# A change to a kernel

A Trainium2 kernel in raw Bass. Each change is traced through the code before it is run; then its result is given, and at the end why.

## The inputs

From the reference program:

~~~python
kernel_name = 'mk_gnn_preln_d4_gnn_r16_56ef97'
~~~

The reference program's inputs, by name, type and shape:

~~~text
x: float32 [3125, 128]
src: int32 [100000]
dst: int32 [100000]
edge_weight: float32 [100000]
L0_gnn_W_msg: float32 [2, 256, 256]
L0_gnn_b_msg: float32 [2, 256]
L0_gnn_W_ih: float32 [2, 384, 256]
L0_gnn_W_hh: float32 [2, 384, 128]
L0_gnn_b_ih: float32 [2, 384]
L0_gnn_b_hh: float32 [2, 384]
L1_gnn_W: float32 [128, 128]
L1_gnn_b: float32 [128]
L2_gnn_W_src: float32 [128, 128]
L2_gnn_b_src: float32 [128]
L2_gnn_W_dst: float32 [128, 128]
L2_gnn_b_dst: float32 [128]
L2_gnn_W_v: float32 [128, 128]
L2_gnn_b_v: float32 [128]
L3_gnn_W1: float32 [128, 128]
L3_gnn_b1: float32 [128]
L3_gnn_W_self: float32 [128, 128]
L3_gnn_W_neigh: float32 [128, 128]
L3_gnn_b_sage: float32 [128]
L3_gnn_W2: float32 [128, 128]
L3_gnn_b2: float32 [128]
~~~

## The kernel

This version passes the check below. Parts that the changes do not touch are left out, as marked.

~~~python
import concourse.bass as bass
from concourse import mybir
from contextlib import ExitStack
N = 3125
E = 100000
P = 128
F = 128
NBR = -(-N // P)
NB = 28
NG = NB // 4
TAIL = N - (NBR - 1) * P
TILE = 128
# ... lines 13 to 22 left out
EPS = 1e-5
# ... lines 24 to 27 left out
NCH = 7
# ... lines 29 to 32 left out
ORDER = [6, 0, 1, 2, 3, 4, 5]
FIRST = [0, 1, 2, 3, 4, 5, 6]
AEV = [2, 1, 3, 4, 5, 6, 7]
# ... lines 36 to 43 left out
def build(nc, a, out):
    f32, bf16, i32 = mybir.dt.float32, mybir.dt.bfloat16, mybir.dt.int32
    ALU, ACT, AX = mybir.AluOpType, mybir.ActivationFunctionType, mybir.AxisListType
    ctx = ExitStack()
    with ctx:
        def sb(name, shape, dt=f32):
            return ctx.enter_context(nc.sbuf_tensor(name, shape, dt))
        def sem(name):
            return ctx.enter_context(nc.semaphore(name))
# ... lines 53 to 65 left out
        X = sb("X", [P, NBR, F])
        AH = sb("AH", [P, NBR, 2 * F])
        A = AH[:, :, 0:F]
        H = AH[:, :, F:2 * F]
        V = sb("V", [P, NB, F])
        HTx = sb("HTx", [P, NB * P + 1])
        HT = HTx[:, 0:NB * P]
        AT = V[:, :, :].rearrange("p b c -> p (b c)")
        VT = sb("VT", [P, NB * P])
        NWB = 29
        WT = sb("WT", [P, NWB, P])
        WD = sb("WD", [P, 5, P])
# ... lines 78 to 81 left out
        bcol = sb("bcol", [P, 2])
        b1bc = sb("b1bc", [P, F])
# ... lines 84 to 107 left out
        cum = sb("cum", [P, NB])
        last_i = sb("last_i", [P, NB], i32)
        deg = sb("deg", [P, NB])
        has = sb("has", [P, NB])
        invdeg = sb("invdeg", [P, NB])
        wlast = sb("wlast", [P, NB])
        dis = sb("dis", [P, NB])
        tmpn = sb("tmpn", [P, NB])
        mean = sb("mean", [P, NB])
        rstd = sb("rstd", [P, NB])
# ... lines 118 to 121 left out
        split3 = sb("split3", [P, NBR, F], bf16)
# ... lines 123 to 162 left out
        split1, split2 = halves[:, :, 0:F], halves[:, :, F:2 * F]
# ... lines 164 to 173 left out
        resid = big[:, 0:NBR * F].rearrange("p (b f) -> p b f", f=F)
        onehot = m2.bitcast(bf16).rearrange("p (s k c) -> p s k c", s=2, c=CW)
        degb = big[:, 0:NBR * P]
# ... lines 177 to 187 left out
        PS = ctx.enter_context(nc.psum_tensor("PS", [P, 8, 512], f32))
# ... lines 189 to 205 left out
        fsem = [sem(f"fsem{j}") for j in range(NCH)]
# ... lines 207 to 222 left out
        lasts = sem("lasts")
        vtd = sem("vtd")
        wsumst = sem("wsumst")
        disv = sem("disv")
# ... lines 227 to 233 left out
        wg = sem("wg")
        sq = sem("sq")
        h_ready = sem("h_ready")
        lnv = sem("lnv")
        lns = sem("lns")
        nstep = sem("nstep")
        tr = sem("tr")
        tre = sem("tre")
        agg = [sem(f"agg{g}") for g in range(NG)]
        tabst = sem("tabst")
        attst = [sem(f"attst{q}") for q in range(2)]
        mm = sem("mm")
        mev = sem("mev")
        gr = sem("gr")
        gact = sem("gact")
        gdve = sem("gdve")
        osem = sem("osem")
# ... lines 251 to 285 left out
        tdone = sem("tdone")
# ... lines 287 to 291 left out
        aev = sem("aev")
        xev = sem("xev")
        xtr = sem("xtr")
# ... lines 295 to 300 stand in the diff
        SUM = [0, 1, 2, 4]
        BQ, B2 = 0, 384
        SZ = NBR * P * CW
        adj_v = adj_d[0:ADJ, :].rearrange("(j r c) u -> j r c u", j=NCH, c=CW)
        def KB(g):
            return min(4, NBR - 4 * g)
        @block.sync
        def _(sp):
# ... lines 309 to 314 left out
            def fill(j):
                sp.dma_start(adj_d[j * SZ:(j + 1) * SZ, :].rearrange("(p k c) u -> p k (c u)", p=P, c=CW),
                             rb[:, 0:2 * CW].unsqueeze(1).to_broadcast([P, NBR, 2 * CW])).then_inc(fsem[j], 16)
            sp.wait_ge(zeroed, 1)
            fill(ORDER[0])
            for k, j in enumerate(ORDER):
# ... lines 321 to 331 left out
                sp.sem_inc(filled, 1)
            for k in range(4):
                sp.dma_start(run_z[:, k * 29:(k + 1) * 29, :], rb[:, 0:896].unsqueeze(1).to_broadcast([P, 29, 896])).then_inc(runz, 16)
# ... lines 335 to 350 left out
            def unzip_pass():
# ... lines 352 to 361 left out
                        cnt_store(q)
                        q += 1
                while q < NQ:
# ... lines 365 to 371 stand in the diff
                        sp.wait_ge(gdve, 4 * NG)
                    if n >= 8:
                        sp.wait_ge(tdone, n - 7)
                    j, b = ORDER[n // NBR], n % NBR
# ... lines 376 to 412 left out
            for g in range(NG):
                sp.wait_ge(mev, MEV_L2 + g + 1)
                sp.dma_start(tab_sv[g * 512:g * 512 + KB(g) * P, :].rearrange("(k p) f -> p k f", p=P), EV[:, g % 2, 0:KB(g), :]).then_inc(attst[g % 2], 16)
                sp.dma_start(tab_d[g * 512:g * 512 + KB(g) * P, :].rearrange("(k p) f -> p k f", p=P), V[:, 4 * g:4 * g + KB(g), :]).then_inc(tabst, 16)
            sp.wait_ge(zsc, 16 * NBR)
            sp.wait_ge(tfg, 16 * EB)
            at_tiles = run_d[0:NC * CE, :].rearrange("(t e) f -> t (e f)", e=TILE)[:, 0:F]
            nf = NC * CT // P
            for b in range(nf):
                sp.dma_start(at_tiles[b * P:(b + 1) * P, :], TF[:, b, :]).then_inc(zt, 16)
# ... lines 423 to 429 stand in the diff
            sp.dma_start(out[(NBR - 1) * P:N, :], X[0:TAIL, NBR - 1, :]).then_inc(zsem, 16)
            sp.wait_ge(zsem, 32)
        @block.gpsimd
        def _(pool):
# ... lines 434 to 455 left out
            def scatter():
# ... lines 457 to 461 left out
                for g in range(NSG + 1):
                    if g < NSG:
                        pool.wait_ge(filled, pool.value_load(gate_i[0:1, g:g + 1], min_val=1, max_val=NCH))
                        pool.sem_inc(opened, 1)
# ... lines 466 to 473 left out
                    if g >= 2:
                        landed(1, g - 2)
                        pool.sem_inc(gdn, 1)
                landed(1, NSG - 1)
                pool.sem_inc(gdn, 1)
            def last_sums():
                pool.wait_ge(lasts, 1)
# ... lines 481 to 483 left out
            def att_pass():
                for j in range(NBR):
                    if j % 4 == 0:
                        pool.wait_ge(mev, MEV_L2 + j // 4 + 1)
                    pool.indirect_dma_start(run_d, bass.IndirectOffsetOnAxis(ap=head_i[:, j:j + 1], axis=0), V[:, j, :], None).then_inc(zsc, 16)
                pool.wait_ge(tabst, 16 * NG)
                for b in range(EB):
                    rows_of(TF[:, b, :], tab_d, tfirst_i[:, b:b + 1], tfg)
                for q in range(2):
                    pool.wait_ge(attst[q], 16 * ((NG + 1 - q) // 2))
# ... lines 494 to 511 left out
        def _(pe):
            def turn4(bank, blocks):
                for k, b in enumerate(blocks):
                    last = nc.tensor.transpose(PS[:, bank, k * P:(k + 1) * P], b, ident[:, :])
                return last
            state = {"tr": 0}
            def turn_nodes(src):
                for g in range(NG):
                    turn_group(src, g)
            def turn_group(src, g):
                n = state["tr"]
                if n >= 2:
                    pe.wait_ge(tre, n - 1)
                turn4(4 + n % 2, [src(4 * g + k) for k in range(KB(g))]).then_inc(tr, 1)
                state["tr"] += 1
# ... lines 527 to 541 left out
            def merge():
# ... lines 543 to 551 left out
                def sums(j):
# ... lines 553 to 557 left out
                    for w in range(n):
                        o = PS[:, 2 + 4 * (j % 2), 8 * w:8 * w + 8]
                        A, B = w4[:, 2 * (4 * j + w), :], w4[:, 2 * (4 * j + w) + 1, :]
# ... lines 561 to 577 left out
            pe.wait_ge(tre, state["tr"])
# ... lines 579 to 612 left out
            pe.wait_ge(h_ready, 1)
            pe.wait_ge(hsr, 1)
            turn_nodes(lambda b: H[:, b, :])
            def first_pass():
                pe.wait_ge(summed, NP)
                pe.wait_ge(bgd, 2)
                pe.wait_ge(tre, state["tr"])
                for ci in range(NCH):
                    s = ci % 2
                    if ci >= 2:
                        pe.wait_ge(aev0, ci - 1)
                    for b in range(NBR):
                        q = ci * len(GRP) + b // 4
                        pe.wait_ge(cvt, ci * NBR + b + 1)
# ... lines 627 to 634 left out
                turn4(5, [xdeg[:, k * P:(k + 1) * P] for k in range(4)]).then_inc(xtr, 1)
# ... lines 636 to 646 left out
                pe.wait_ge(fadd, NCH)
# ... lines 648 to 650 left out
                pe.wait_ge(aev0, NCH)
            def prefix():
                pe.wait_ge(gdve, 2 * (NG - 2) + 1)
                nc.tensor.matmul(PS[:, 7, 0:NBR], tri[:, :], deg[:, 0:NBR], start=True, stop=True)
                nc.tensor.matmul(PS[:, 7, 32:32 + NBR], ones[:, :], deg[:, 0:NBR], start=True, stop=True).then_inc(pfx, 1)
            def dense_pass(d, tile, after):
                f = {"n": 0}
                def fold(bank, w):
                    s = f["n"] % 2
                    f["n"] += 1
                    pe.wait_ge(xrd, d + 1)
                    pe.wait_ge(ohd, NCH * d + f["n"])
                    for k in range(4):
                        for m in range(3):
                            last = nc.tensor.matmul(PS[:, bank, 0:w], xsp[:, m, k, :], onehot[:, s, k, 0:w], start=False, stop=k == 3 and m == 2, skip_group_check=True)
                    last.then_inc(acc, 1)
                for ci, j in enumerate(ORDER):
                    bank = 6 if ci == 0 else 4 + ci % 2
                    if ci >= 3:
                        pe.wait_ge(aev, NCH * (d - 1) + AEV[ci - 2])
                    for b in range(NBR):
# ... lines 672 to 677 stand in the diff
                    if ci == 1:
                        fold(6, P)
                    if ci >= 1:
                        after(ORDER[ci - 1])
                after(ORDER[-1])
# ... lines 683 to 688 stand in the diff
                    for k, h in enumerate((split1, split2, split3)):
                        last = nc.tensor.matmul(o, h[:, b, :], rhs, start=b == 0 and k == 0, stop=b == NBR - 1 and k == 2, skip_group_check=True)
                    if b == sum(GRP[b // 4]) - 1:
                        last.then_inc(gdone, 1)
                return tile
            def weights(ci, b, o):
                n = ci * NBR + b
                pe.wait_ge(wld[n % 8], 16 * (n // 8 + 1))
                last = nc.tensor.matmul(o, V[:, b, :], wslot[n % 8][:, :, 0], start=b == 0, stop=b == NBR - 1, skip_group_check=True)
                last.then_inc(tdone, 1)
            def att_pass():
# ... lines 700 to 714 left out
                def values(h, c, young):
# ... lines 716 to 718 left out
                    turn4(6 + q, [G[:, h, k, F:2 * F] for k in range(CT)]).then_inc(gv, 1)
                def turn_back(q, c, young):
# ... lines 721 to 724 left out
                    turn4(3, [DN[:, q, k * P:(k + 1) * P] for k in range(CT)]).then_inc(back, 1)
# ... lines 726 to 743 left out
                body(0, True, False)
                with nc.Fori(1, IT - 1, engines=(pe.engine,), head_slot={pe.engine: 0}) as i:
                    body(i, False, False)
# ... lines 747 to 753 stand in the diff
                    pe.wait_ge(h_ready, 2)
                    turn_nodes(lambda b: H[:, b, :])
# ... lines 756 to 762 stand in the diff
                        pe.wait_ge(gdve, 2 * free - 1)
                    if r == 0:
                        pe.wait_ge(dmd, g + 1)
                        if g == 1:
                            pe.wait_ge(degd, 1)
                    b0 = 0 if r else 4 * (g % 2)
                    for k in range(KB(g)):
                        n = slice(g * 512 + k * P, g * 512 + (k + 1) * P)
                        nc.tensor.matmul(PS[:, b0 + k, :], dm[:, n], bg[:, r, :], start=True, stop=False)
                        nc.tensor.matmul(PS[:, b0 + k, 0:256], HT[:, n], hh[:, 0:2, :], start=False, stop=False)
                        nc.tensor.matmul(PS[:, b0 + k, 384:512], HT[:, n], hh[:, 2, :], start=False, stop=False)
                        nc.tensor.matmul(PS[:, b0 + k, 0:384], VT[:, n], US[:, r, 1, :], start=False, stop=False)
                        last = nc.tensor.matmul(PS[:, b0 + k, 0:384], AT[:, n], US[:, r, 0, :], start=False, stop=True)
                    last.then_inc(gr, 1)
                    st["gr"] += 1
                if r == 0:
                    first_pass()
                    for g in range(NG):
# ... lines 781 to 792 stand in the diff
                        if st["mm"]:
                            pe.wait_ge(mev, st["mm"])
                    elif g >= 2:
                        pe.wait_ge(mev, st["mm"] - 1)
                    groups(g).then_inc(mm, 1)
                    st["mm"] += 1
            def xw(g):
# ... lines 800 to 812 stand in the diff
                for k in range(KB(g)):
                    o = PS[:, 4 * (g % 2) + k, 0:384]
                    nc.tensor.matmul(o, HT[:, g * 512 + k * P:g * 512 + (k + 1) * P], WT[:, 26:29, :], start=True, stop=False)
                    last = nc.tensor.matmul(o, onesb[0:96, :], bq3[:, 0:384], start=False, stop=True)
                return last
# ... lines 818 to 830 stand in the diff
                if n >= 2:
                    pe.wait_ge(scl, n - 1)
                for k in range(KB(g)):
                    b = 4 * g + k
                    last = nc.tensor.matmul(PS[:, n % 2, k * P:(k + 1) * P], invdeg[:, b:b + 1].to_broadcast([P, P]), ident[:, :], start=True, stop=True)
                last.then_inc(inv, 1)
                st["inv"] += 1
            dense_pass(3, counts(3, 1), scale)
            pe.wait_ge(scl, NG)
# ... lines 840 to 843 left out
            product(hidden)
            pe.wait_ge(mev, st["mm"])
            def last_product(g):
                for k in range(KB(g)):
                    nc.tensor.matmul(PS[:, 6 + g % 2, k * P:(k + 1) * P], HT[:, g * 512 + k * P:g * 512 + (k + 1) * P], WD[:, 4, :], start=True, stop=False)
                    last = nc.tensor.matmul(PS[:, 6 + g % 2, k * P:(k + 1) * P], onesb[0:96, :], bq3[:, 384:512], start=False, stop=True)
                return last
# ... lines 851 to 857 stand in the diff
                    act.wait_ge(tr, n + 1)
                    nc.scalar.activation(d, PS[:, 4 + n % 2, 0:d.free_size()], ACT.Copy).then_inc(tre, 1)
                    state["tr"] += 1
            def groups(t):
                return [t[:, g * 512:g * 512 + KB(g) * P] for g in range(NG)]
            wt = WT[:, :, :].rearrange("p b c -> p (b c)")
            def ln_sqrt(n):
                act.wait_ge(lnv, n)
                nc.scalar.activation(rstd[:, 0:NBR], tmpn[:, 0:NBR], ACT.Sqrt).then_inc(lns, 1)
            def take_agg(d, cols, raw, after):
                raw()
                nc.scalar.activation(xcols[:, 0:NW], PS[:, 6, X0 - 6 * CW:X0 - 6 * CW + NW], ACT.Copy).then_inc(xev, 1)
                for n, ci in enumerate([1, 0, 2, 3, 4, 5, 6]):
                    j, bank = ORDER[ci], 6 if ci == 0 else 4 + ci % 2
                    act.wait_ge(acc, NCH * (d - 1) + n + 1)
                    nc.scalar.activation(cols[:, j * CW:j * CW + KB(j) * P], PS[:, bank, 0:KB(j) * P], ACT.Copy).then_inc(aev, 1)
                    if ci == 0:
                        after(ORDER[0])
                    elif ci >= 2:
                        after(ORDER[ci - 1])
                after(ORDER[-1])
            def att_pass():
                def fifth(q, c, young):
# ... lines 881 to 883 left out
                    nc.scalar.activation(Ee[:, q, :], PS[:, q, :], ACT.Relu, scale=-0.8).then_inc(ge, 1)
# ... lines 885 to 891 left out
                def body(i, first, final):
                    for h in range(R):
# ... lines 894 to 900 left out
                        nc.scalar.activation(PS[:, 4 + q, :], PS[:, q, :], ACT.Relu).then_inc(gx, 1)
                        act.wait_ge(gx, c + 1)
                        nc.scalar.activation(D01[:, q, CE:2 * CE], D01[:, q, CE:2 * CE], ACT.Exp, scale=-1.0)
                        nc.scalar.activation(PS[:, 4 + q, :], PS[:, 4 + q, :], ACT.Exp, scale=-1.0).then_inc(gp, 1)
# ... lines 905 to 923 left out
            for k, n in enumerate(("L1_gnn_W", "L3_gnn_W1", "L3_gnn_W_self", "L3_gnn_W_neigh", "L3_gnn_W2")):
                act.dma_start(WD[:, k, :], a[n]).then_inc(ldw, 16)
            act.dma_start(bcol[:, 0:1], a["L3_gnn_b1"].rearrange("(f o) -> f o", o=1)).then_inc(ldw, 16)
            act.dma_start(bcol[:, 1:2], a["L3_gnn_b_sage"].rearrange("(f o) -> f o", o=1)).then_inc(ldw, 16)
            act.dma_start(b1bc[:, :], a["L1_gnn_b"].partition_broadcast(P)).then_inc(ldw, 16)
# ... lines 929 to 936 left out
            act.dma_start(X[:, 0:NBR - 1, :], a["x"][0:(NBR - 1) * P, :].rearrange("(j p) f -> p j f", p=P)).then_inc(xld, 16)
            act.dma_start(X[0:TAIL, NBR - 1, :], a["x"][(NBR - 1) * P:N, :]).then_inc(xld, 16)
# ... lines 939 to 950 left out
            for t in range(2):
# ... lines 952 to 954 left out
                nc.scalar.activation(bst[:, t, 0, :], PS[0:96, 4, 0:384], ACT.Copy).then_inc(cg, 1)
# ... lines 956 to 959 left out
            for t in range(2):
                act.wait_ge(bgr, t + 1)
                nc.scalar.activation(bg[:, t, :], PS[:, t, :], ACT.Copy).then_inc(bgd, 1)
            ln_sqrt(1)
            take(groups(HT))
            def first_pass():
                for ci, j in enumerate(FIRST):
                    s = ci % 2
                    act.wait_ge(gdone, (ci + 1) * len(GRP))
                    if ci == NCH - 1:
                        nc.scalar.activation(xcols[:, 0:NW], PS[:, s, X0 - 6 * CW:X0 - 6 * CW + NW], ACT.Copy)
                        nc.scalar.activation(xdeg[:, 0:NW], PS[:, 2 + s, X0 - 6 * CW:X0 - 6 * CW + NW], ACT.Copy).then_inc(xev, 1)
# ... lines 972 to 974 left out
                    nc.scalar.activation(VT[:, j * CW:j * CW + real], PS[:, 2 + s, 0:real], ACT.Copy).then_inc(aev0, 1)
                for j in range(NCH):
                    act.wait_ge(fadd, j + 1)
                    n = slice(j * CW, j * CW + KB(j) * P)
                    nc.scalar.activation(dm[0:96, n], degb[0:96, n], ACT.Copy).then_inc(dgr, 1)
            for r in range(2):
                if r:
                    take(groups(HT))
                def gates(g):
                    state["gr"] += 1
                    act.wait_ge(gr, state["gr"])
                    if state["gr"] > 1:
                        act.wait_ge(gdve, 2 * (state["gr"] - 1))
                    n = slice(0, KB(g))
                    b = slice(0, KB(g)) if r else slice(4 * (g % 2), 4 * (g % 2) + KB(g))
                    nc.scalar.activation(rgate.rearrange("p (k c) -> p k c", c=P)[:, n, :], PS[:, b, 0:128], ACT.Sigmoid)
                    nc.scalar.activation(omz.rearrange("p (k c) -> p k c", c=P)[:, n, :], PS[:, b, 128:256], ACT.Sigmoid, scale=-1.0).then_inc(gact, 1)
                    act.wait_ge(gdve, 2 * state["gr"] - 1)
                    nc.scalar.activation(tnh[:, 0:KB(g) * P], cand[:, 0:KB(g) * P], ACT.Tanh).then_inc(gact, 1)
                if r == 0:
                    first_pass()
                    for g in range(NG):
                        gates(g)
# ... lines 998 to 1015 stand in the diff
                act.wait_ge(mm, state["mm"] + 1)
                if g >= 2:
                    act.wait_ge(attst[g % 2], 16 * (g // 2))
                n = KB(g)
                b0 = 4 * (g % 2)
                nc.scalar.activation(EV[:, g % 2, 0:n, :], PS[:, b0:b0 + n, 0:256], ACT.Copy)
                nc.scalar.activation(V[:, 4 * g:4 * g + n, :], PS[:, b0:b0 + n, 256:384], ACT.Copy).then_inc(mev, 1)
# ... lines 1023 to 1034 stand in the diff
                nc.scalar.activation(groups(HT)[g], PS[:, 6 + g % 2, 0:KB(g) * P], ACT.Relu, bias=bcol[:, 1:2]).then_inc(mev, 1)
                state["mm"] += 1
            for g in range(NG):
                act.wait_ge(mm, state["mm"] + 1)
                nc.scalar.activation(H[:, 4 * g:4 * g + KB(g), :], PS[:, 6 + g % 2, 0:KB(g) * P].rearrange("p (k c) -> p k c", c=P), ACT.Relu).then_inc(mev, 1)
                state["mm"] += 1
        @block.vector
        def _(dve):
            chain = {"n": 0}
            def step(ins):
                chain["n"] += 1
                ins.then_inc(nstep, 1)
                dve.wait_ge(nstep, chain["n"])
# ... lines 1048 to 1055 left out
            v.memset(X[:, NBR - 1:NBR, :], 0.0).then_inc(cleared, 4)
# ... lines 1057 to 1096 left out
            dve.sem_inc(prep2, 1)
# ... lines 1098 to 1120 left out
            dve.sem_inc(bqd, 1)
# ... lines 1122 to 1127 left out
            def bc(t):
                return t[:, 0:NBR].unsqueeze(2).to_broadcast([P, NBR, F])
            def layernorm(n):
                x, c, h = X[:, 0:NBR, :], A[:, 0:NBR, :], H[:, 0:NBR, :]
                step(v.tensor_reduce(mean[:, 0:NBR], x, AX.X, ALU.add))
                step(v.tensor_scalar(mean[:, 0:NBR], mean[:, 0:NBR], 1.0 / F, None, ALU.mult))
                step(v.tensor_tensor(c, x, bc(mean), ALU.subtract))
                step(v.tensor_tensor(h, c, c, ALU.mult))
                step(v.tensor_reduce(tmpn[:, 0:NBR], h, AX.X, ALU.add))
                v.tensor_scalar(tmpn[:, 0:NBR], tmpn[:, 0:NBR], 1.0 / F, EPS, ALU.mult, ALU.add).then_inc(lnv, 1)
                dve.wait_ge(lns, n)
                step(v.reciprocal(rstd[:, 0:NBR], rstd[:, 0:NBR]))
                v.scalar_tensor_tensor(h, c, 0.0, bc(rstd), ALU.max, ALU.mult).then_inc(h_ready, 1)
            def merge():
                def equal(j):
# ... lines 1143 to 1150 left out
                    v.tensor_tensor(T[:, n * WIN:n * (WIN + TILE)].rearrange("p (w e) -> p w e", e=TILE), rows[:, :, TILE:WIN], keys[:, :, 1, :].to_broadcast([P, n, TILE]), ALU.is_equal).then_inc(eqd, 1)
# ... lines 1152 to 1167 left out
            dve.sem_inc(bgp, 1)
# ... lines 1169 to 1172 left out
            v.tensor_scalar(cut_t, keep_t, BIG, -BIG, ALU.mult, ALU.add).then_inc(cutd, 1)
# ... lines 1174 to 1187 left out
            v.tensor_scalar(head_t, head_t, -1.0, None, ALU.add).then_inc(segm, 1)
# ... lines 1189 to 1192 left out
            v.tensor_tensor_scan(carry[:, 1:TR + 1], tails[:, 1, :], tails[:, 0, :], 0.0, ALU.mult, ALU.add).then_inc(carryd, 1)
# ... lines 1194 to 1200 left out
            for j in range(NCH):
                v.tensor_scalar(hdj[:, j, :], hd[:, :], float(-j * CW), None, ALU.add)
            step(v.tensor_copy(nidentb[:, :], nident[:, :]))
            dve.wait_ge(pst, 7)
            step(v.tensor_copy(head_e[:, :], pv[:, 2048:2048 + TR]))
            dve.wait_ge(xld, 32)
# ... lines 1207 to 1215 stand in the diff
                step(v.tensor_copy(split2, scratch))
                step(v.tensor_tensor(split3[:, :, :], scratch, split2, ALU.subtract))
                dve.sem_inc(hsr, 1)
# ... lines 1219 to 1222 left out
            def split_extras(d, bank):
# ... lines 1224 to 1228 left out
                v.tensor_tensor(x[2], xcols, x[1], ALU.subtract).then_inc(xrd, 1)
            def first_pass():
# ... lines 1231 to 1235 left out
                for n in range(NCH + 1):
# ... lines 1237 to 1240 left out
                    if n >= 1:
                        j, s = n - 1, (n - 1) % 2
                        c = slice(j * CW, j * CW + KB(j) * P)
                        dve.wait_ge(fold0, j + 1)
                        dve.wait_ge(aev0, j + 1)
                        v.tensor_tensor(AT[:, c], AT[:, c], PS[:, 4 + s, 0:KB(j) * P], ALU.add)
                        step(v.tensor_tensor(degb[:, c], VT[:, c], PS[:, 6 + s, 0:KB(j) * P], ALU.add))
                        v.tensor_tensor(VT[:, c], degb[:, c], HT[:, c], ALU.mult).then_inc(fadd, 1)
                dve.wait_ge(dnm, 1)
# ... lines 1250 to 1255 stand in the diff
                step(v.tensor_copy(cum[:, r_], PS[:, 7, 32:32 + NBR]))
                step(v.tensor_tensor_scan(offs[:, r_], ones[:, r_], cum[:, r_], 0.0, ALU.mult, ALU.add))
                step(v.tensor_tensor(offs[:, r_], offs[:, r_], cum[:, r_], ALU.subtract))
                step(v.tensor_tensor(cum[:, r_], offs[:, r_], PS[:, 7, 0:NBR], ALU.add))
                step(v.tensor_tensor(trow[:, r_], cum[:, r_], deg[:, r_], ALU.add))
                step(v.tensor_scalar(trow[:, r_], trow[:, r_], -1.0, 0.0, ALU.add, ALU.max))
                v.tensor_copy(last_i[:, r_], trow[:, r_]).then_inc(lasts, 1)
                dve.wait_ge(lasts, 1)
                step(v.tensor_scalar(trow[:, r_], nval[:, r_], float(NC * CE), None, ALU.add))
                step(v.tensor_tensor(cum[:, r_], cum[:, r_], trow[:, r_], ALU.subtract))
                step(v.tensor_tensor(cum[:, r_], cum[:, r_], has[:, r_], ALU.mult))
                step(v.tensor_tensor(cum[:, r_], cum[:, r_], trow[:, r_], ALU.add))
                step(v.tensor_copy(head_i[:, r_], cum[:, r_]))
                step(v.tensor_scalar(invdeg[:, :], deg[:, :], 1.0, None, ALU.max))
                step(v.reciprocal(invdeg[:, :], invdeg[:, :]))
                step(v.tensor_tensor(invdeg[:, :], invdeg[:, :], has[:, :], ALU.mult))
            def dense_pass(d, after):
                def hot(n, j):
                    if NCH * (d - 1) + n >= 2:
                        dve.wait_ge(acc, NCH * (d - 1) + n - 1)
                    hots(n % 2, j)
                split_extras(d, 7)
                n = 0
                for ci, j in enumerate(ORDER):
                    if ci >= 1:
                        hot(n, j)
                        n += 1
                    if ci == 1:
                        hot(n, ORDER[0])
                        n += 1
                    if ci >= 1:
                        after(ORDER[ci - 1])
                after(ORDER[-1])
# ... lines 1289 to 1297 left out
            def att_pass():
# ... lines 1299 to 1301 left out
                dve.sem_inc(gstaged, 1)
                dve.wait_ge(tre, TRE_L2)
                dve.wait_ge(mm, MEV_L2 + NG)
# ... lines 1305 to 1312 left out
                def weighted(h, c):
# ... lines 1314 to 1316 left out
                    v.tensor_tensor(NV[:, q, :], D01[:, q, CE:2 * CE], PS[:, 6 + q, :], ALU.mult).then_inc(gback, 1)
                def denominator(h, c, young, chunk0):
# ... lines 1319 to 1323 left out
                    v.tensor_tensor_scan(DN[:, q, :], PS[:, 4 + q, :], D01[:, q, CE:2 * CE], DN[:, 1 - q, CE - 1:CE], ALU.mult, ALU.add).then_inc(gback, 1)
                def numerator(h, c):
                    q = h % 2
                    dve.wait_ge(gback, GB * c + 1)
                    v.tensor_tensor_scan(ST[:, q, :], PS[:, 4 + q, :], NV[:, q, :], ST[:, 1 - q, CE - 1:CE], ALU.mult, ALU.add).then_inc(gback, 1)
                def body(i, first, final):
                    for h in range(R):
# ... lines 1331 to 1339 left out
                        v.tensor_tensor_scan(RB[:, e0 + 1:e0 + CE + 1], mring[:, h, :], PS[:, q, :], RB[:, e0:e0 + 1], ALU.add, ALU.max).then_inc(gfront, 1)
# ... lines 1341 to 1357 left out
            st = {"gr": 0, "inv": 0}
            dve.wait_ge(h_ready, 1)
            dve.wait_ge(maskst, 16)
            dve.wait_ge(segst, 16)
            dve.wait_ge(wsumst, 16)
# ... lines 1363 to 1372 stand in the diff
                    w = KB(g) * P
                    for p in (32, 64):
                        x = low[p:p + 32, 0:w]
                        step(v.tensor_tensor(x, degb[p:p + 32, c], dm[p:p + 32, c], ALU.subtract))
                        if p == 64:
                            step(v.tensor_copy(dm[p:p + 32, c], x))
                            step(v.tensor_tensor(x, x, dm[p:p + 32, c], ALU.subtract))
                        last = v.tensor_copy(dm[p:p + 32, c], x)
                    last.then_inc(dmd, 1)
                def gates(g):
                    n = st["gr"]
                    b0 = 0 if r else 4 * (g % 2)
                    kk = slice(4 * g, 4 * g + KB(g))
                    dve.wait_ge(gact, 2 * n + 1)
                    cd = cand.rearrange("p (k c) -> p k c", c=P)[:, 0:KB(g), :]
                    tn = tnh.rearrange("p (k c) -> p k c", c=P)[:, 0:KB(g), :]
                    oz = omz.rearrange("p (k c) -> p k c", c=P)[:, 0:KB(g), :]
                    step(v.tensor_tensor(cd, rgate.rearrange("p (k c) -> p k c", c=P)[:, 0:KB(g), :], PS[:, b0:b0 + KB(g), 384:512], ALU.mult))
                    v.tensor_tensor(cd, cd, PS[:, b0:b0 + KB(g), 256:384], ALU.add).then_inc(gdve, 1)
                    dve.wait_ge(gact, 2 * n + 2)
                    step(v.tensor_tensor(tn, tn, H[:, kk, :], ALU.subtract))
                    step(v.tensor_tensor(tn, tn, oz, ALU.mult))
                    step(v.tensor_tensor(tn, tn, has[:, kk].unsqueeze(2).to_broadcast([P, KB(g), F]), ALU.mult))
                    v.tensor_tensor(H[:, kk, :], H[:, kk, :], tn, ALU.add).then_inc(gdve, 1)
                    st["gr"] += 1
                if r == 0:
                    first_pass()
                    degrees(0)
                    for g in range(NG):
# ... lines 1402 to 1443 stand in the diff
                dve.wait_ge(aev, NCH * 2 + AEV[ORDER.index(g)])
                c = slice(g * 512, g * 512 + KB(g) * P)
                v.tensor_tensor(AT[:, c], AT[:, c], PS[:, n % 2, 0:KB(g) * P], ALU.mult).then_inc(scl, 1)
# ... lines 1447 to 1459 stand in the diff
        "L2_gnn_b_dst", "L2_gnn_W_v", "L2_gnn_b_v", "L3_gnn_W1", "L3_gnn_b1", "L3_gnn_W_self",
        "L3_gnn_W_neigh", "L3_gnn_b_sage", "L3_gnn_W2", "L3_gnn_b2"]
def kernel(**inputs):
# ... lines 1463 to 1475 left out
~~~

## The check

Each version is built for the chip and then run in the instruction-level simulator with its race detector on. The run must end, and the outputs must be finite and agree with the reference within bounds. A version can fail by a data race, a semaphore race, a deadlock, NaN or inf, wrong values, a read of memory that it has not written, or a refusal by the build. The simulator fills memory that was never written with NaN and refuses most reads of bytes that still belong to an earlier tile.

## Change 1, to the kernel above

~~~diff
--- before.py
+++ after.py
@@ -295,6 +295,9 @@
         xrd = sem("xrd")
         ohd = sem("ohd")
         hsr = sem("hsr")
+        hg = sem("hg")
+        tv = sem("tv")
+        tve = sem("tve")
         inv = sem("inv")
         scl = sem("scl")
         block = ctx.enter_context(nc.Block())
@@ -365,7 +368,7 @@
                     cnt_store(q)
                     q += 1
             def weight_pass():
-                sp.wait_ge(vtd, 1)
+                sp.wait_ge(vtd, NG)
                 for n in range(NTL):
                     if n == 4:
                         sp.wait_ge(gdone, 2 * NQ)
@@ -423,7 +426,7 @@
             sp.dma_start(at_tiles[nf * P:NC * CT, :], TF[0:NC * CT - nf * P, nf, :]).then_inc(zt, 16)
             sp.wait_ge(zt, 16 * (nf + 1))
             att_pass()
-            sp.wait_ge(h_ready, 5)
+            sp.wait_ge(hg, 2 * NG + 1)
             count_pass(1)
             sp.wait_ge(osem, 1)
             sp.dma_start(out[0:(NBR - 1) * P, :].rearrange("(j p) f -> p j f", p=P), X[:, 0:NBR - 1, :]).then_inc(zsem, 16)
@@ -672,6 +675,8 @@
                         tile(ci, b, PS[:, bank, :])
                     if ci == 0:
                         pe.wait_ge(xev, d + 1)
+                        if d == 1:
+                            pe.wait_ge(lasts, 1)
                         turn4(7, [xcols[:, k * P:(k + 1) * P] for k in range(4)]).then_inc(xtr, 1)
                     else:
                         fold(bank, CW)
@@ -683,6 +688,8 @@
             def counts(d, take):
                 def tile(ci, b, o):
                     q = ci * len(GRP) + b // 4
+                    if d == 3 and ci == 0 and b % 4 == 0:
+                        pe.wait_ge(hsr, 2 + NG + b // 4)
                     if b % 4 == 0:
                         pe.wait_ge(cld[q % 4], 16 * (take * len(range(q % 4, NQ, 4)) + q // 4 + 1))
                     rhs = ring[q % 4][:, (b % 4) * CW:(b % 4 + 1) * CW]
@@ -747,7 +754,7 @@
                 body(IT - 1, False, True)
                 for c in (NC - 2, NC - 1):
                     turn_back(c % 2, c, False)
-            st = {"mm": 0, "gr": 0, "inv": 0}
+            st = {"mm": 0, "gr": 0, "inv": 0, "tv": 0}
             for r in range(2):
                 o = r * 13
                 if r:
@@ -756,7 +763,7 @@
                 hh = WT[:, o + 10:o + 13, :]
                 def gates(g):
                     if r:
-                        pe.wait_ge(vtd, 1)
+                        pe.wait_ge(vtd, NG)
                         pe.wait_ge(aev, AEV[ORDER.index(g)])
                     free = st["gr"] - (0 if r else 1)
                     if free > 0:
@@ -781,12 +788,9 @@
                         gates(g)
                     prefix()
                 else:
-                    pe.wait_ge(hsr, 2)
+                    pe.wait_ge(hsr, 1 + NG)
                     pe.wait_ge(tre, state["tr"])
                     dense_pass(1, counts(1, 0), gates)
-            pe.wait_ge(h_ready, 3)
-            turn_nodes(lambda b: H[:, b, :])
-            pe.wait_ge(tre, state["tr"])
             def product(groups, alternate=True):
                 for g in range(NG):
                     if g == 0 or not alternate:
@@ -800,13 +804,29 @@
                 for k in range(KB(g)):
                     last = nc.tensor.matmul(PS[:, 6 + g % 2, k * P:(k + 1) * P], HT[:, g * 512 + k * P:g * 512 + (k + 1) * P], WD[:, 0, :], start=True, stop=True)
                 return last
-            product(xw)
+            for g in range(NG + 1):
+                if g < NG:
+                    pe.wait_ge(hg, g + 1)
+                    turn_group(lambda b: H[:, b, :], g)
+                if g >= 1:
+                    pe.wait_ge(tre, TRE_R1 + g)
+                    if g >= 3:
+                        pe.wait_ge(mev, g - 2)
+                    xw(g - 1).then_inc(mm, 1)
+                    st["mm"] += 1
             pe.wait_ge(mev, st["mm"])
-            dense_pass(2, weights, lambda g: None)
+            def lower(g):
+                n = st["tv"]
+                pe.wait_ge(aev, NCH + AEV[ORDER.index(g)])
+                if n >= 2:
+                    pe.wait_ge(tve, n - 1)
+                turn4(n % 2, [VT[:, b * P:(b + 1) * P] for b in range(4 * g, 4 * g + KB(g))]).then_inc(tv, 1)
+                st["tv"] += 1
+            dense_pass(2, weights, lower)
             pe.wait_ge(aev, NCH * 2)
-            turn_nodes(lambda b: VT[:, b * P:(b + 1) * P])
-            pe.wait_ge(h_ready, 4)
-            turn_nodes(lambda b: H[:, b, :])
+            for g in range(NG):
+                pe.wait_ge(hg, NG + g + 1)
+                turn_group(lambda b: H[:, b, :], g)
             pe.wait_ge(tre, state["tr"])
             pe.wait_ge(bqd, 1)
             def qkv(g):
@@ -818,13 +838,21 @@
             product(qkv)
             pe.wait_ge(mev, st["mm"])
             att_pass()
-            pe.wait_ge(h_ready, 5)
-            turn_nodes(lambda b: H[:, b, :])
-            pe.wait_ge(tre, state["tr"])
-            product(lambda g: nc.tensor.matmul(PS[:, 6 + g % 2, 0:KB(g) * P], WD[:, 1, :], HT[:, g * 512:g * 512 + KB(g) * P], start=True, stop=True))
-            pe.wait_ge(mev, st["mm"])
-            turn_nodes(lambda b: VT[:, b * P:(b + 1) * P])
-            pe.wait_ge(hsr, 3)
+            def first_layer(g):
+                return nc.tensor.matmul(PS[:, 6 + g % 2, 0:KB(g) * P], WD[:, 1, :], HT[:, g * 512:g * 512 + KB(g) * P], start=True, stop=True)
+            for s in range(NG + 2):
+                if s < NG:
+                    pe.wait_ge(hg, 2 * NG + s + 1)
+                    turn_group(lambda b: H[:, b, :], s)
+                if 1 <= s <= NG:
+                    pe.wait_ge(tre, TRE_L2 + TAKEN_H[s - 1])
+                    if s >= 3:
+                        pe.wait_ge(mev, MEV_L2 + NG + s - 2)
+                    first_layer(s - 1).then_inc(mm, 1)
+                    st["mm"] += 1
+                if s >= 2:
+                    pe.wait_ge(mev, MEV_L2 + NG + s - 1)
+                    turn_group(lambda b: VT[:, b * P:(b + 1) * P], s - 2)
             pe.wait_ge(tre, state["tr"])
             def scale(g):
                 n = st["inv"]
@@ -851,7 +879,7 @@
             product(last_product)
         @block.scalar
         def _(act):
-            state = {"tr": 0, "mm": 0, "gr": 0}
+            state = {"tr": 0, "mm": 0, "gr": 0, "tv": 0}
             def take(dests):
                 for d in dests:
                     n = state["tr"]
@@ -998,18 +1026,25 @@
                 else:
                     take_agg(1, AT, lambda: act.wait_ge(gdone, NQ + len(GRP)), gates)
             act.wait_ge(disv, 1)
-            nc.scalar.activation(dis[:, :], tmpn[:, :], ACT.Sqrt).then_inc(sq, 1)
+            nc.scalar.activation(dis[:, :], cum[:, :], ACT.Sqrt).then_inc(sq, 1)
             ln_sqrt(2)
-            take(groups(HT))
-            for g in range(NG):
-                act.wait_ge(mm, state["mm"] + 1)
-                for k in range(KB(g)):
-                    last = nc.scalar.activation(V[:, 4 * g + k, :], PS[:, 6 + g % 2, k * P:(k + 1) * P], ACT.Copy, scale=dis[:, 4 * g + k:4 * g + k + 1])
-                last.then_inc(mev, 1)
-                state["mm"] += 1
+            for s in range(NG + 1):
+                if s < NG:
+                    take(groups(HT)[s:s + 1])
+                if s >= 1:
+                    g = s - 1
+                    act.wait_ge(mm, state["mm"] + 1)
+                    for k in range(KB(g)):
+                        last = nc.scalar.activation(V[:, 4 * g + k, :], PS[:, 6 + g % 2, k * P:(k + 1) * P], ACT.Copy, scale=dis[:, 4 * g + k:4 * g + k + 1])
+                    last.then_inc(mev, 1)
+                    state["mm"] += 1
             assert state["mm"] == MEV_L1
-            take_agg(2, VT, lambda: act.wait_ge(tdone, NBR), lambda g: None)
-            take([A[:, 4 * g:4 * g + KB(g), :] for g in range(NG)])
+            def lower(g):
+                n = state["tv"]
+                act.wait_ge(tv, n + 1)
+                nc.scalar.activation(A[:, 4 * g:4 * g + KB(g), :], PS[:, n % 2, 0:KB(g) * P], ACT.Copy).then_inc(tve, 1)
+                state["tv"] += 1
+            take_agg(2, VT, lambda: act.wait_ge(tdone, NBR), lower)
             ln_sqrt(3)
             take(groups(HT))
             for g in range(NG):
@@ -1023,12 +1058,15 @@
                 state["mm"] += 1
             att_pass()
             ln_sqrt(4)
-            take(groups(HT))
-            for g in range(NG):
-                act.wait_ge(mm, state["mm"] + 1)
-                nc.scalar.activation(groups(VT)[g], PS[:, 6 + g % 2, 0:KB(g) * P], ACT.Relu, bias=bcol[:, 0:1]).then_inc(mev, 1)
-                state["mm"] += 1
-            take([V[:, 4 * g:4 * g + KB(g), :] for g in range(NG)])
+            for s in range(NG + 2):
+                if s < NG:
+                    take(groups(HT)[s:s + 1])
+                if 1 <= s <= NG:
+                    act.wait_ge(mm, state["mm"] + 1)
+                    nc.scalar.activation(groups(VT)[s - 1], PS[:, 6 + (s - 1) % 2, 0:KB(s - 1) * P], ACT.Relu, bias=bcol[:, 0:1]).then_inc(mev, 1)
+                    state["mm"] += 1
+                if s >= 2:
+                    take([V[:, 4 * (s - 2):4 * (s - 2) + KB(s - 2), :]])
             take_agg(3, AT, lambda: act.wait_ge(gdone, 2 * NQ + len(GRP)), lambda g: None)
             for g in range(NG):
                 act.wait_ge(mm, state["mm"] + 1)
@@ -1207,9 +1245,29 @@
             dve.wait_ge(pwt, 2)
             layernorm(1)
             v.memset(VT[:, N:NBR * P], 0.0)
-            def gathered():
+            def block(g):
+                return slice(4 * g, 4 * g + KB(g))
+            def row(x, g):
+                return x[:, block(g)].unsqueeze(2).to_broadcast([P, KB(g), F])
+            def stats(g, c):
+                k = block(g)
+                step(v.tensor_reduce(mean[:, k], X[:, k, :], AX.X, ALU.add))
+                step(v.tensor_scalar(mean[:, k], mean[:, k], 1.0 / F, None, ALU.mult))
+                step(v.tensor_tensor(c[:, k, :], X[:, k, :], row(mean, g), ALU.subtract))
+                step(v.tensor_tensor(H[:, k, :], c[:, k, :], c[:, k, :], ALU.mult))
+                step(v.tensor_reduce(tmpn[:, k], H[:, k, :], AX.X, ALU.add))
+                step(v.tensor_scalar(tmpn[:, k], tmpn[:, k], 1.0 / F, EPS, ALU.mult, ALU.add))
+            def normalise(n, c):
+                dve.wait_ge(lns, n)
+                step(v.reciprocal(rstd[:, 0:NBR], rstd[:, 0:NBR]))
                 for g in range(NG):
-                    dve.wait_ge(agg[g], 16 * KB(g))
+                    v.scalar_tensor_tensor(H[:, block(g), :], c[:, block(g), :], 0.0, row(rstd, g), ALU.max, ALU.mult).then_inc(hg, 1)
+            def split_group(h, scratch, g):
+                k = block(g)
+                step(v.tensor_copy(split1[:, k, :], h[:, k, :]))
+                step(v.tensor_tensor(scratch[:, k, :], h[:, k, :], split1[:, k, :], ALU.subtract))
+                step(v.tensor_copy(split2[:, k, :], scratch[:, k, :]))
+                v.tensor_tensor(split3[:, k, :], scratch[:, k, :], split2[:, k, :], ALU.subtract).then_inc(hsr, 1)
             def split(h, scratch):
                 step(v.tensor_copy(split1, h))
                 step(v.tensor_tensor(scratch, h, split1, ALU.subtract))
@@ -1250,6 +1308,13 @@
                 step(v.tensor_copy(deg[:, 0:NBR], PS[:, 6, 0:NBR]))
                 step(v.tensor_scalar(has[:, :], deg[:, :], 1.0, None, ALU.min))
                 dve.sem_inc(degd, 1)
+            def norms():
+                dve.wait_ge(wg, 16 * NBR)
+                step(v.tensor_tensor(wlast[:, :], wlast[:, :], has[:, :], ALU.mult))
+                step(v.tensor_scalar(wlast[:, :], wlast[:, :], 1.0, None, ALU.add))
+                step(v.tensor_scalar(cum[:, :], wlast[:, :], 1e-30, None, ALU.max))
+                v.reciprocal(cum[:, :], cum[:, :]).then_inc(disv, 1)
+                step(v.tensor_scalar(wlast[:, :], wlast[:, :], 0.0, None, ALU.is_gt))
             def places():
                 dve.wait_ge(pfx, 1)
                 r_ = slice(0, NBR)
@@ -1363,10 +1428,11 @@
             split(H[:, 0:NBR, :], V[:, 0:NBR, :])
             for r in range(2):
                 if r:
-                    dve.wait_ge(h_ready, 2)
-                    split(H[:, 0:NBR, :], V[:, 0:NBR, :])
-                    dve.wait_ge(tre, TRE_R1)
-                    v.tensor_tensor(VT[:, 0:NBR * P], degb, HT[:, 0:NBR * P], ALU.mult).then_inc(vtd, 1)
+                    for g in range(NG):
+                        dve.wait_ge(tre, TRE_R1 - NG + g + 1)
+                        c = slice(g * 512, g * 512 + KB(g) * P)
+                        v.tensor_tensor(VT[:, c], degb[:, c], HT[:, c], ALU.mult).then_inc(vtd, 1)
+                    places()
                 def degrees(g):
                     dve.wait_ge(dgr, g + 1)
                     c = slice(g * 512, g * 512 + KB(g) * P)
@@ -1402,42 +1468,50 @@
                         if g + 1 < NG:
                             degrees(g + 1)
                         gates(g)
-                    dve.wait_ge(gdve, 2 * st["gr"])
-                    dve.sem_inc(h_ready, 1)
-                    places()
+                        dve.wait_ge(gdve, 2 * st["gr"])
+                        if g == NG - 1:
+                            dve.sem_inc(h_ready, 1)
+                        split_group(H, V, g)
                 else:
-                    dense_pass(1, gates)
-                    dve.wait_ge(gdve, 2 * st["gr"])
-            dve.wait_ge(wg, 16 * NBR)
-            step(v.tensor_tensor(wlast[:, :], wlast[:, :], has[:, :], ALU.mult))
-            step(v.tensor_scalar(wlast[:, :], wlast[:, :], 1.0, None, ALU.add))
-            step(v.tensor_scalar(tmpn[:, :], wlast[:, :], 1e-30, None, ALU.max))
-            v.reciprocal(tmpn[:, :], tmpn[:, :]).then_inc(disv, 1)
-            step(v.tensor_scalar(wlast[:, :], wlast[:, :], 0.0, None, ALU.is_gt))
+                    def second(g):
+                        gates(g)
+                        dve.wait_ge(gdve, 2 * st["gr"])
+                        step(v.tensor_tensor(X[:, block(g), :], X[:, block(g), :], H[:, block(g), :], ALU.add))
+                        stats(g, V)
+                        if g == 1:
+                            norms()
+                    dense_pass(1, second)
+            dve.sem_inc(lnv, 1)
             dve.wait_ge(sq, 1)
             step(v.tensor_tensor(dis[:, :], dis[:, :], wlast[:, :], ALU.mult))
-            step(v.tensor_tensor(X[:, 0:NBR, :], X[:, 0:NBR, :], H[:, 0:NBR, :], ALU.add))
-            layernorm(2)
-            dve.wait_ge(h_ready, 3)
-            dense_pass(2, lambda g: None)
-            dve.wait_ge(tre, TRE_L1)
-            r_ = slice(0, NBR)
-            step(v.tensor_tensor(A[:, r_, :], A[:, r_, :], V[:, r_, :], ALU.add))
-            step(v.tensor_tensor(A[:, r_, :], A[:, r_, :], bc(dis), ALU.mult))
-            step(v.tensor_tensor(A[:, r_, :], A[:, r_, :], b1bc[:, :].unsqueeze(1).to_broadcast([P, NBR, F]), ALU.add))
-            step(v.tensor_tensor(X[:, r_, :], X[:, r_, :], A[:, r_, :], ALU.add))
-            layernorm(3)
-            dve.wait_ge(h_ready, 4)
+            normalise(2, V)
+            dve.wait_ge(hg, NG)
+            def third(g):
+                k = block(g)
+                dve.wait_ge(tve, 1 + ORDER.index(g))
+                step(v.tensor_tensor(A[:, k, :], A[:, k, :], V[:, k, :], ALU.add))
+                step(v.tensor_tensor(A[:, k, :], A[:, k, :], row(dis, g), ALU.mult))
+                step(v.tensor_tensor(A[:, k, :], A[:, k, :], b1bc[:, :].unsqueeze(1).to_broadcast([P, KB(g), F]), ALU.add))
+                step(v.tensor_tensor(X[:, k, :], X[:, k, :], A[:, k, :], ALU.add))
+                stats(g, A)
+            dense_pass(2, third)
+            dve.sem_inc(lnv, 1)
+            normalise(3, A)
+            dve.wait_ge(hg, 2 * NG)
             att_pass()
-            gathered()
-            step(v.reciprocal(H[:, r_, :], H[:, r_, :]))
-            step(v.tensor_tensor(A[:, r_, :], A[:, r_, :], H[:, r_, :], ALU.mult))
-            step(v.tensor_tensor(A[:, r_, :], A[:, r_, :], bc(has), ALU.mult))
-            step(v.tensor_tensor(X[:, r_, :], X[:, r_, :], A[:, r_, :], ALU.add))
-            layernorm(4)
-            dve.wait_ge(h_ready, 5)
-            dve.wait_ge(tre, TRE_H1N)
-            split(V[:, 0:NBR, :], resid)
+            for g in range(NG):
+                k = block(g)
+                dve.wait_ge(agg[g], 16 * KB(g))
+                step(v.reciprocal(H[:, k, :], H[:, k, :]))
+                step(v.tensor_tensor(A[:, k, :], A[:, k, :], H[:, k, :], ALU.mult))
+                step(v.tensor_tensor(A[:, k, :], A[:, k, :], row(has, g), ALU.mult))
+                step(v.tensor_tensor(X[:, k, :], X[:, k, :], A[:, k, :], ALU.add))
+                stats(g, A)
+            dve.sem_inc(lnv, 1)
+            normalise(4, A)
+            for g in range(NG):
+                dve.wait_ge(tre, TRE_L2 + TAKEN_V[g])
+                split_group(V, resid, g)
             def scale(g):
                 n = st["inv"]
                 dve.wait_ge(inv, n + 1)
@@ -1447,13 +1521,13 @@
                 st["inv"] += 1
             dense_pass(3, scale)
             dve.wait_ge(mev, MEV_L1 + 4 * NG)
-            v.tensor_tensor(X[:, r_, :], X[:, r_, :], H[:, r_, :], ALU.add).then_inc(osem, 1)
+            v.tensor_tensor(X[:, 0:NBR, :], X[:, 0:NBR, :], H[:, 0:NBR, :], ALU.add).then_inc(osem, 1)
 MEV_L1 = NG
 MEV_L2 = NG
 TRE_R1 = 8 + 2 * NG
-TRE_L1 = 8 + 4 * NG
-TRE_L2 = 8 + 5 * NG
-TRE_H1N = 8 + 7 * NG
+TRE_L2 = 8 + 4 * NG
+TAKEN_H = [1, 2] + [3 + 2 * k for k in range(NG - 2)]
+TAKEN_V = [4 + 2 * k for k in range(NG - 2)] + [2 * NG - 1, 2 * NG]
 GF, GB = 1, 3
 _INS = ["x", "src", "dst", "edge_weight", "L0_gnn_W_msg", "L0_gnn_b_msg", "L0_gnn_W_ih", "L0_gnn_W_hh",
         "L0_gnn_b_ih", "L0_gnn_b_hh", "L1_gnn_W", "L1_gnn_b", "L2_gnn_W_src", "L2_gnn_b_src", "L2_gnn_W_dst",
~~~

### Trace

1. Hunks in order.
 - New semaphores `hg`, `tv`, `tve`.
 - Sync: `weight_pass` waits `vtd` for NG instead of 1; `count_pass(1)` waits `hg` 2·NG+1 instead of `h_ready` 5.
 - PE: `lasts` wait before `turn4(7,…)` at d=1; per-group `hsr` waits at d=3; `vtd` NG in `gates`; `hsr` 1+NG before pass 1; the L1 turn and `xw` interleaved; `lower` (banks 0/1, `tv`/`tve`) in pass 2; L3 turn/`first_layer`/turn pipeline.
 - ACT: `dis` from `cum`; matching interleaves; `lower` writes A.
 - DVE: per-group `stats`, `normalise`, `split_group`; `norms` moved into pass 1; `places` moved to r=1; `h_ready` stops at 2.
 - Constants: `TRE_L2` 8+4·NG, `TAKEN_H`, `TAKEN_V`.

2. Counts. NBR=25, NG=7, KB=4 for g<6 and KB(6)=1. `tre`: 8 initial turns, 7 for r=0, 7 for r=1 give 22 = `TRE_R1`; L1 H gives 29; L2 H gives 36 = 8+4·7. The VT turn left that counter, so the new constant agrees. `mev`: 7 after L1, 14 after qkv, 21 after `first_layer`, 28 = `MEV_L1 + 4 * NG` after hidden and... L1 7, qkv 14, first layer 21, hidden 28, last 35; 7+28=35 covers the last product.

3. `hsr`: first split 1; seven `split_group` make 8 = `1 + NG`; L3 makes 9..15. At d=3, `2 + NG + b // 4` is 9 at b=0, 12 at b=12, 15 at b=24. Groups are split in order 0..6, so each wait covers its blocks.

4. Does `split_group(H, V, g)` in r=0 destroy AT, which is a view of V? It writes AT columns 512g onwards after `dve.wait_ge(gdve, 2 * st["gr"])`. That count follows ACT's read of group g, which follows `gr`, after PE's last AT read of g. Later groups use other columns. ACT's pass-1 writes to AT follow `acc`, which follows `hsr` 8. Closed.

5. Could split1/split2 (`halves`, definition left out) overlap something live in the r=0 gates? In r=1 the splits are live while gates use HT, VT, AT, dm, rgate, cand and H, and degb was read after the old r=1 split, so none overlaps. Only `low`, in `degrees`, has no such witness; its definition is left out.

6. `places` after r=1's VT products: it reads bank 7, written by `prefix`. Can PE overwrite bank 7 first? r=1 turns use 4/5, `tile` uses 6, gates 0-3; the one bank 7 write is `turn4(7,…)`, now behind `pe.wait_ge(lasts, 1)`, and `lasts` comes after both bank 7 reads. `places` needs `pfx` (already issued on PE) and `tre` up to 22, so no cycle. VT[c] is rewritten after `tre` 16..22, which follow PE's r=0 gates in queue order.

7. `second(g)` in pass 1: X adds H[g], then `stats(g, V)` overwrites V block g and H block g. PE's group g reads of AT are complete through `gr`/`gact`/`gdve`; ACT writes other columns. `norms` runs at g=1 and waits `wg`; its pool gathers wait `lasts`, already given. `cum` is no longer read by `places`, whose uses are stepped, so `tmpn` stays for variances; ACT waits `disv` before reading `cum`.

8. L1 pipeline. PE order: turn 0, turn 1, xw 0, turn 2, xw 1, …, turn 6, xw 5, xw 6. `xw(g-1)` waits `TRE_R1 + g`: 23 for g=1, 26 for g=4, 29 for g=7. Bank 6+(g-1)%2 was last used by xw(g-3), evicted at `mev` g-2. ACT takes s then evicts s-1, the same order. V block g is overwritten by ACT only after `mm`, after turn g, after `hg` g+1, which is the completed read of c in V. Banks 4-6 of pass 1 were read by ACT before `lns` 2, which precedes `hg` 1.

9. Pass 2, cyclic wait on `lower`? First trip: PE at ci=1 folds banks 5 and 6, then `lower(6)` waits `aev` 7+2; ACT evicts ci=1, ci=0, then waits `tv` 1. PE turns into bank 0; ACT writes A block 6, `tve` 1; DVE `third(6)` waits 1. DVE had already issued hots 0 and 1. Middle: PE's ci=3 fold needs hot 3, after `third(0)` at `tve` 2, which needs ACT's `lower(0)` after evicting ci=2, whose hot preceded `third(0)`. Last: `lower(5)` waits `aev` 14, `tv` 7. No cycle. Bank n%2 is reused after `tve` n-1. All 128 columns of VT block 24 are written.

10. A: is it free when `lower` writes it? Layer 2's centred values sit in V, and pass-1 PE readers ended before. `third` reads A after its `tve`, V block g is unchanged, and `dis` was stepped. The A destination form matches the removed `take` of the same slices. H scratch writes follow all H turns (`mev` 7).

11. L2: PE turns H after `hg` 8..14; DVE waits `hg` 14 before attention. The gather loop waits `agg[g]` at 16·KB(g) and touches block g only.

12. L3 order on ACT: H0, H1, H2, V0, H3, V1, H4, V2, H5, V3, H6, V4, V5, V6. H positions 1,2,3,5,7,9,11 equal `TAKEN_H`; V positions 4,6,8,10,12,13,14 equal `TAKEN_V`. PE issues turns in that order. V turn s-2 waits `mev` 14+s-1, the eviction of that group; bank 6/7 reuse waits 14+s-2.

13. `normalise(4, A)` has no closing `hg` wait. If halves lay over A, would a split overwrite unread A? Split g waits the V g take, after H g's take, after `hg` 15+g, when that read is complete. `count_pass(1)` starts at `hg` 15, when attention and gathers are finished; the ring's definition is left out, but nothing printed puts it over A.

14. Early weight loads: `vtd` now precedes `places`. `weight_pass` comes behind the count loads, throttled through pass 1, so `places` is over by then. The local `block(g)` shadows the outer name only inside the vector function; `r_` is replaced at its last use.

15. Weighing: every counter agrees, and every printed overlap has a wait. The riskiest access is the late bank 7 read in `places`, closed by `pe.wait_ge(lasts, 1)`. The remaining doubt is in unseen aliases (`low`, ring). The forecast is a pass.

Verdict before the run: it passes the check (chance of passing: 80 in 100).

### Result

The version passed the check. It also gave the right result on a Trainium2 chip.

## Why change 1 passed

A near version failed with a data race:

~~~text
PsumBankConflict: PSUM bank conflict (core 0): PE WRITE(PS) and the earlier DVE READ(PS) both use PSUM bank 7, partitions 0-31, and nothing orders them: the earlier instruction is DVE instruction #902 and engine PE is only synchronized with DVE instructions through #891.
Prior Instruction I-15553 : DVE TensorTensor wait:S[nstep]>=182 out=[dt.float32@cum_set:[[28, 128], [1, 25]]] in=[dt.float32@offs_set:[[28, 128], [1, 25]], dt.float32@PS_set+3584:[[4096, 128], [1, 25]]] op=AluOpType.add  update:S[nstep]++1
[cut]
~~~

From that version to this one:

~~~diff
--- before.py
+++ after.py
@@ -676,4 +676,6 @@
                     if ci == 0:
                         pe.wait_ge(xev, d + 1)
+                        if d == 1:
+                            pe.wait_ge(lasts, 1)
                         turn4(7, [xcols[:, k * P:(k + 1) * P] for k in range(4)]).then_inc(xtr, 1)
                     else:
~~~

The place most easily broken is PSUM bank 7 in round 1. `places()`, which reads the prefix sums there, used to run at the end of round 0, before the second split. PE's old `pe.wait_ge(hsr, 2)` therefore came after those reads. The change splits per group in round 0 and moves `places()` behind the `vtd` products, so `pe.wait_ge(hsr, 1 + NG)` no longer covers it. `xev`, raised by ACT, does not either. `pe.wait_ge(lasts, 1)` restores the order: `lasts` is raised by the copy into `last_i`, behind both stepped reads of bank 7.

The near version lacks only that wait. Its message names a DVE TensorTensor reading `PS_set+3584`, which is 7·512, so bank 7, column 0, with `offs` in and `cum` out: `tensor_tensor(cum[:, r_], offs[:, r_], PS[:, 7, 0:NBR], ALU.add)`. The PE write is likely `turn4(7, ...)`. Seven `vtd` products and four `places` instructions end at #902, so #891 is likely the last `split_group` instruction, the one that brings `hsr` to 8.

The deciding rule is the Trainium skill's PSUM page: two engines must not touch one bank and quadrant at once. The message reports the same rule.

The trace in hindsight. Step 6 decided it: it found the late bank 7 reads, the single later write and the `lasts` wait, and step 15 ranked that access as the riskiest. Step 2 has one false phrase, "28 = `MEV_L1 + 4 * NG` after hidden": the expression is 7 + 28 = 35 and hidden ends at 28. The same sentence goes on to give 35 for the last product, which is right.

The `TAKEN_H`, `TAKEN_V`, `hsr`, `tre` and `aev` counts recompute as stated. Steps 5, 13 and 14 lean in part on left-out lines: `low`, `halves`, the ring, and the position of the weight pass. The pass settles those for the simulator; the chip run gave the right result.

To carry over. When a PSUM reader is moved later on its engine, or a semaphore is raised earlier than before, check which wait of the bank's next writer used to cover that reader and whether one still does.
